# A change to a kernel

A Trainium2 kernel in raw Bass. Each change is traced through the code before it is run; then its result is given, and at the end why.

## The kernel

This version passes the check below. Parts that the changes do not touch are left out, as marked.

~~~python
from contextlib import ExitStack
import concourse.bass as bass
from concourse import mybir
P = 128
QUAD = 32
T = 512
ALU = mybir.AluOpType
ACT = mybir.ActivationFunctionType
AXIS_X = mybir.AxisListType.X
F32 = mybir.dt.float32
F32R = mybir.dt.float32r
I32 = mybir.dt.int32
M4, M5, M2, M3, M1, M7, M6 = range(7)
# ... lines 14 to 23 stand in the diff
    ZERO_POINT = 7.5
    RING6 = 6
    FIRST = [("U", 0), ("U", 1), ("D", 0, 0), ("D", 0, 1), ("U", 2), ("U", 3), ("D", 1, 0), ("D", 1, 1),
             ("U", 4), ("U", 5), ("D", 2, 0), ("D", 2, 1), ("U", 6), ("U", 7), ("D", 3, 0), ("D", 3, 1)]
    MIDDLE = [("U", 0), ("U", 1), ("U", 2), ("D", 0, 0), ("D", 0, 1), ("U", 3), ("U", 4), ("D", 1, 0), ("D", 1, 1),
              ("U", 5), ("U", 6), ("D", 2, 0), ("D", 2, 1), ("U", 7), ("W", 0), ("W", 1), ("D", 3, 0), ("D", 3, 1)]
    LAST = [("U", 0), ("U", 1), ("U", 2), ("D", 0, 0), ("D", 0, 1), ("U", 3), ("U", 4), ("D", 1, 0), ("D", 1, 1),
            ("U", 5), ("U", 6), ("U", 7), ("D", 2, 0), ("D", 2, 1), ("D", 3, 0), ("D", 3, 1)]
# ... lines 32 to 36 left out
    def slots(s):
        return MIDDLE if s < SBS - 1 else LAST
    def uid(unit):
        return unit[1] if unit[0] == "U" else NP + 2 * unit[1] + unit[2]
    def chain_no(s, unit):
        return UNITS * (s - 1) + [v for v in slots(s) if v[0] != "W"].index(unit)
    MODULATED = [3, 4, 6, 7, 8, 10, 11, 12]
    def x2_set(s, p):
        return p % 2 + (2 if s == SBS - 1 and p >= NP - 2 else 0)
    def up_no(s, p):
        return NP * (s - 1) + p
    def down_no(s, ph, dd):
        return NP * s + 2 * ph + dd
    FIRST_TILE = {("W", 0, 0): 0, ("W", 0, 1): 4}
    for n, unit in enumerate(FIRST):
        FIRST_TILE[unit] = 8 + 4 * n + (8 if n >= 14 else 0)
    FIRST_TILE[("W", 1, 0)], FIRST_TILE[("W", 1, 1)] = 64, 68
    with ExitStack() as ctx:
        base = (nc.sbuf_base + 63) // 64 * 64
        place = {}
# ... lines 57 to 63 stand in the diff
        def sb(name, shape, dt, over, skip=0):
            return nc.alloc_sbuf_tensor_at(name, shape, dt, offset=place[over] + skip)
        x1_lo = sb("x1_lo", [P, 7, 2 * T], F32R, "x1")
        x1_sum = sb("x1_sum", [P, 7, 2 * T], F32, "x1")
        x1_hi = sb("x1_hi", [P, 7, 2 * T], F32R, "x1", 28672)
        x2_place = [("x2", 0), ("x2", 28672), ("x1", 0), ("x1", 28672)]
        x2_hi = [sb(f"x2_hi{v}", [P, 7, T], F32R, over, skip) for v, (over, skip) in enumerate(x2_place)]
        x2_lo = [sb(f"x2_lo{v}", [P, 7, T], F32R, over, skip + 14336) for v, (over, skip) in enumerate(x2_place)]
        x2_sum = [sb(f"x2_sum{v}", [P, 7, T], F32, over, skip + 14336) for v, (over, skip) in enumerate(x2_place)]
        f = [sb(f"f{v}", [P, 4, T], F32, "f", 8192 * v) for v in range(2)]
        fz = sb("fz", [P, 2, 2, T], F32, "f")
        ring = [sb(f"ring{v}", [P, 7, 2, 2 * P], F32R, "ring", 14336 * v) for v in range(2)]
        w2_in_ring = ([sb(f"w2_ring{k}", [P, 2, D], F32R, "ring", 4096 * k) for k in range(3)]
                      + [sb("w2_ring3", [P, 2, D], F32R, "ring", 14336)])
        res = sb("res", [P, KD, 2, T], F32, "res")
        xt = sb("xt", [P, 2, KD, T], F32, "xt")
        xt_lo = sb("xt_lo", [P, 2, KD, T], F32R, "xt")
        xm_hi = sb("xm_hi", [P, KD, T], F32R, "xm_hi")
        s4 = sb("s4", [P, T], F32, "s4")
        c21 = sb("c21", [P, T], F32, "c21")
        gate = sb("gate", [P, KD, BATCH], F32, "gate")
# ... lines 85 to 91 stand in the diff
        b_spare = bias[:, NH + 3 * KD + 2:NH + 3 * KD + 3]
        x1p_hi = sb("x1p_hi", [P, KD, 2, T], F32R, "x1")
        x1p_lo = sb("x1p_lo", [P, KD, 2, T], F32R, "x1", 16384)
        x1p = sb("x1p", [P, KD, 2, T], F32, "x1", 16384)
        made = sb("made", [P, 2, 5, 2, 2 * P], F32R, "x1", 32768)
        made_sum = sb("made_sum", [P, 2, 5, 2, 2 * P], F32, "x1", 32768)
        lora = sb("lora", [P, 2, D], F32R, "x1", 53248)
        lora_up, lora_down = lora[:, 0, :], lora[:, 1, :]
        x2p_hi = sb("x2p_hi", [P, 2, 2, 2, T], F32R, "x2")
        x2p_lo = sb("x2p_lo", [P, 2, 2, 2, T], F32R, "x2", 16384)
        code = [sb(f"code{v}", [P, 1024], I32, "x2", 32768 + 4096 * v) for v in range(2)] + [sb("code2", [P, 1024], I32, "codes2")]
        whole = [sb(f"whole{v}", [P, 1024], F32, "x2", 32768 + 4096 * v) for v in range(2)] + [sb("whole2", [P, 1024], F32, "codes2")]
        scale = [sb(f"scale{v}", [P, 1024], F32, "x2", 40960 + 4096 * v) for v in range(2)] + [sb("scale2", [P, 1024], F32, "s4")]
        plain = [sb("plain0", [P, 2, 1024], F32R, "x2", 49152), sb("plain1", [P, 2, 1024], F32R, "ring", 14336 + 4096)]
        full = f[0]
        wide = sb("wide", [P, NH, P], F32R, "f", 8192)
        raw_tables = sb("raw_tables", [P, 2 * D + NH * P], F32, "res")
        THREE = 3 * QUAD
# ... lines 110 to 117 stand in the diff
        made_w2 = nc.dram_tensor("made_w2", [KD, P, 2 * D], F32, kind="Internal").ap()
# ... lines 119 to 125 stand in the diff
        code_loaded = [sem(f"code_loaded{v}") for v in range(3)]
        scales_copied, first_scales_copied, w3_loaded = sem("scales_copied"), sem("first_scales_copied"), sem("w3_loaded")
        scale_loaded = [sem(f"scale_loaded{v}") for v in range(3)]
        res_loaded, out_stored = sem("res_loaded"), sem("out_stored")
        w_loaded = [[sem(f"w_loaded{v}_{o}") for o in range(7)] for v in range(2)]
        w2_loaded = [sem(f"w2_loaded{k}") for k in range(KD)]
        w2_stored = sem("w2_stored")
        plain_stored = [sem(f"plain_stored{v}") for v in range(2)]
        made_stored = [sem(f"made_stored{v}") for v in range(2)]
        gate_ready, gate_done, bias_done = sem("gate_ready"), sem("gate_done"), sem("bias_done")
        w2_cast, w2_split, tab_cast, tab_split = sem("w2_cast"), sem("w2_split"), sem("tab_cast"), sem("tab_split")
        x_summed, x_gated, x_shifted = sem("x_summed"), sem("x_gated"), sem("x_shifted")
        x_mod_dve, x_mod_act, x_hi_done, x_split = sem("x_mod_dve"), sem("x_mod_act"), sem("x_hi_done"), sem("x_split")
        w_step, z_ready, z_done = sem("w_step"), sem("z_ready"), sem("z_done")
        x1_summed, x1_hi_done, x1_split = sem("x1_summed"), sem("x1_hi_done"), sem("x1_split")
        x1p_hi_done, x1p_split = sem("x1p_hi_done"), sem("x1p_split")
        dequantized, lora_ready, whole_done = sem("dequantized"), sem("lora_ready"), sem("whole_done")
        plain_hi, plain_split = sem("plain_hi"), sem("plain_split")
        made_summed, made_hi, made_split = sem("made_summed"), sem("made_hi"), sem("made_split")
        tile_done, full_done, x2p_hi_done, x2p_split = (
            sem("tile_done"), sem("full_done"), sem("x2p_hi_done"), sem("x2p_split"))
        prod = [sem(f"prod{o}") for o in range(7)]
        s4_done, e_done, c21_done, t_done = sem("s4_done"), sem("e_done"), sem("c21_done"), sem("t_done")
        relu_done, q_up_done, q_down_done = sem("relu_done"), sem("q_up_done"), sem("q_down_done")
        res_done, res_fixed, res_summed = sem("res_done"), sem("res_fixed"), sem("res_summed")
        x2_summed, x2_hi_done, x2_split = ([sem(f"{name}{v}") for v in range(2)] for name in ("x2_summed", "x2_hi_done", "x2_split"))
# ... lines 152 to 160 left out
        def wait_bank(eng, bank, s, n):
            if n >= 2:
                before, s0 = slots(s)[n - 2], s
# ... lines 164 to 170 left out
            else:
                before, s0 = slots(s - 1)[16 + n], s - 1
            if before[0] == "W":
                eng.wait_ge(z_done, 8 * (s0 + 1) + 4 * before[1] + bank + 1)
            elif before[0] == "D":
                eng.wait_ge(res_done, 4 * down_no(s0, before[1], before[2]) + (1, 2, 3, 4)[bank])
            elif bank == BB:
                eng.wait_ge(q_up_done, up_no(s0, before[1]) + 1)
            else:
                eng.wait_ge(relu_done, 4 * up_no(s0, before[1]) + (1, 2, 3, 4)[bank])
# ... lines 181 to 186 left out
        def occupant_done(eng, s, n, o):
            if n >= 2 or s > 1:
                before, s0 = (slots(s)[n - 2], s) if n >= 2 else (slots(s - 1)[16 + n], s - 1)
                if before[0] != "W":
                    eng.wait_ge(prod[o], chain_no(s0, before) + 1)
                elif before[1] == 0:
                    if o < 6:
                        wait_step(eng, s0 + 1, KD + o // 2)
                    else:
                        eng.wait_ge(prod[o], chain_no(s0, slots(s0)[n - 4]) + 1)
                elif o < 2:
                    wait_step(eng, s0 + 1, 2 * KD - 1)
                else:
                    eng.wait_ge(prod[o], chain_no(s0, slots(s0)[n - 4]) + 1)
# ... lines 201 to 209 left out
        block = ctx.enter_context(nc.Block())
        @block.sync
        def _(sp):
            def load_x(s, t):
                j, k = divmod(t, KD)
                if s > 0:
# ... lines 216 to 221 stand in the diff
                sp.dma_start(code[u % 3][:], codes[uid(FIRST[u])]).then_inc(code_loaded[u % 3], 16)
            def load_scale(u):
                if u >= 3:
                    sp.wait_ge(dequantized, u - 3 + 1)
                rows = made_s[uid(FIRST[u])].rearrange("h c v -> (h c) v").unsqueeze(1)
                sp.dma_start(scale[u % 3][:], rows.to_broadcast([2 * COPIES, P // 2 // COPIES, 1024])).then_inc(scale_loaded[u % 3], 16)
            def copy_scales(units, copied):
                n = units.stop - units.start
                sp.dma_start(made_s[units], scales[units].unsqueeze(2).to_broadcast([n, 2, COPIES, 1024])).then_inc(copied, 16)
            def store_plain(u):
                sp.wait_ge(plain_split, u + 1)
                for h in range(2):
                    for a in range(2):
                        part = plain[u % 2][:, h, :].rearrange("p (i q a c) -> p i q a c", i=2, q=2, a=2)[:, a, :, a, :]
                        dest = made_w[uid(FIRST[u]), 5 + a, :, 2 * P * h:2 * P * h + 2 * P].rearrange("p (q c) -> p q c", q=2)
                        sp.dma_start(dest, part.bitcast(F32)).then_inc(plain_stored[u % 2], 16)
            def store_made(u):
                sp.wait_ge(made_split, u + 1)
                sp.dma_start(made_w[uid(FIRST[u]), 0:5].rearrange("c p v -> p c v"),
                             made[:, u % 2].rearrange("p c h v -> p c (h v)").bitcast(F32)).then_inc(made_stored[u % 2], 16)
            def load_unit(s, n):
                unit = slots(s)[n]
                for o in range(7):
                    occupant_done(sp, s, n, o)
                    sp.dma_start(ring[n % 2][:, o].rearrange("p h v -> p (h v)").bitcast(F32),
                                 made_w[uid(unit), W_PLACE[o]]).then_inc(w_loaded[n % 2][o], 16)
            def load_w2(s):
                for k, (n, o) in enumerate(((12, M5), (12, M3), (12, M7), (13, M5))):
                    sp.wait_ge(prod[o], chain_no(s, slots(s)[n]) + 1)
                    sp.dma_start(w2_in_ring[k][:].rearrange("p h v -> p (h v)").bitcast(F32),
                                 made_w2[k]).then_inc(w2_loaded[k], 16)
            def load_res(s):
                sp.dma_start(res[:].rearrange("p k j t -> p k (j t)"), x[s]).then_inc(res_loaded, 16)
            def store_out(s, dd):
# ... lines 256 to 264 stand in the diff
            sp.dma_start(raw_tables[0:THREE, 0:2 * D + T], tables[:, 0:2 * D + T]).then_inc(tables_loaded, 16)
            load_x(0, 5)
            load_x(0, 7)
            load_codes(0)
            load_x(0, 6)
            sp.wait_ge(first_scales_copied, 16)
# ... lines 271 to 273 left out
            copy_scales(slice(2, UNITS), scales_copied)
            sp.dma_start(raw_tables[0:THREE, 2 * D + T:], tables[:, 2 * D + T:]).then_inc(rest_loaded, 16)
            load_codes(2)
            sp.wait_ge(scales_copied, 16)
            load_scale(2)
            sp.wait_ge(w2_split, KD)
            for k in range(KD):
                sp.dma_start(made_w2[k], w2_in_ring[k][:].rearrange("p h v -> p (h v)").bitcast(F32)).then_inc(w2_stored, 16)
            load_scale(3)
            for u in range(UNITS):
                if u + 4 < UNITS:
# ... lines 285 to 291 stand in the diff
                if 2 <= u < 10:
                    load_x(1, u - 2)
                store_made(u)
            for v in range(2):
                sp.wait_ge(plain_stored[v], 64 * (UNITS // 2))
                sp.wait_ge(made_stored[v], 16 * (UNITS // 2))
            sp.wait_ge(w2_stored, 16 * KD)
            for s in range(1, SBS):
                for n, unit in enumerate(slots(s)):
# ... lines 301 to 307 left out
                    if n == 2:
                        sp.wait_ge(out_stored, 64 * s)
                        load_res(s)
                    if s < SBS - 1 and n < 8:
                        load_x(s + 1, n)
            s = SBS - 1
# ... lines 314 to 321 stand in the diff
                j, k = divmod(t, KD)
                act.wait_ge(x_gated, gate_no(s, t))
                if s == 0 and t == ON_ACT[0]:
                    act.wait_ge(gate_done, KD + 1)
                for b in range(PER):
                    part = xt[:, j, k, b * SEQ:(b + 1) * SEQ]
                    batch = 2 * PER * s + PER * j + b
                    done = act.activation(part, part, ACT.Identity, bias=gated[:, t, b:b + 1],
                                          scale=gate_n[:, k, batch:batch + 1])
                done.then_inc(x_mod_act, 1)
            def x_high(s, t):
                j, k = divmod(t, KD)
                if s == 0 and t in ON_DVE:
                    act.wait_ge(x_mod_dve, ON_DVE.index(t) + 1)
                else:
                    act.wait_ge(x_mod_act, gate_no(s, t))
                if 8 * s + t >= KD:
                    wait_step(act, *divmod(8 * s + t - KD, 8))
                act.copy(xm_hi[:, k, :], xt[:, j, k, :]).then_inc(x_hi_done, 1)
            def w2_high(k):
                act.wait_ge(w2_raw[k], 16)
                act.copy(w2_in_ring[k][:, 0, :], raw_w2[:, k, :]).then_inc(w2_cast, 1)
            def z_tile(s, j, m, bank):
                act.wait_ge(z_ready, 8 * s + 4 * j + m + 1)
                if s == 0:
                    dest = x1p[:, m, j, :]
                elif m // 2 == j:
                    dest = x1_sum[:, X_PLACE[M5 if j else M2], (m % 2) * T:(m % 2 + 1) * T]
                else:
                    dest = fz[:, m // 2, m % 2, :]
                    if s == 1:
                        act.wait_ge(x2p_split, 4 * NP)
                    else:
                        act.wait_ge(x2_split[0], 5 * (up_no(s - 1, NP - 2) // 2) + 5)
                act.activation(dest, ps[bank][:], ACT.Relu, bias=b2[:, m:m + 1]).then_inc(z_done, 1)
            def x1_high(s, place, needs):
# ... lines 358 to 365 left out
                act.copy(x1_hi[:, place, :], x1_sum[:, place, :]).then_inc(x1_hi_done, 1)
# ... lines 367 to 371 left out
            def x1p_high(j, m):
                act.wait_ge(z_done, 4 * j + m + 2)
                act.copy(x1p_hi[:, m:m + 2, j, :], x1p[:, m:m + 2, j, :]).then_inc(x1p_hi_done, 1)
            def plain_high(u):
# ... lines 376 to 379 left out
                act.copy(plain[u % 2][:, 0, :], whole[u % 3][:]).then_inc(plain_hi, 1)
            def made_high(u):
                act.wait_ge(made_summed, 4 * u + 4)
                act.copy(made[:, u % 2, :, 0, :], made_sum[:, u % 2, :, 1, :]).then_inc(made_hi, 1)
            def full_tile(u, t):
# ... lines 385 to 391 left out
                act.activation(full[:, r % 4, :], ps[tile % RING6][:], ACT.Relu,
                               bias=b_up[:, p + NP * a:p + NP * a + 1]).then_inc(full_done, 1)
                act.wait_ge(full_done, r + 1)
                if p >= 2 and t == 0:
                    act.wait_ge(tile_done, 4 * FIRST.index(("D", p // 2 - 1, 1)) + 4)
                act.copy(x2p_hi[:, p % 2, a, j, :], full[:, r % 4, :]).then_inc(x2p_hi_done, 1)
            def keep_m4(s, n):
                ci = chain_no(s, slots(s)[n])
                act.wait_ge(prod[M4], ci + 1)
                if ci >= 1:
                    act.wait_ge(e_done, ci)
                act.copy(s4[:], ps[4 * (n % 2) + BA][:]).then_inc(s4_done, 1)
            def keep_c21(s, n):
                ui = up_no(s, slots(s)[n][1])
                act.wait_ge(prod[M2], chain_no(s, slots(s)[n]) + 1)
                if ui >= 1:
                    act.wait_ge(q_up_done, ui)
                act.copy(c21[:], ps[4 * (n % 2) + BA][:]).then_inc(c21_done, 1)
            def relu(s, n, bank):
# ... lines 411 to 420 left out
                act.wait_ge(prod[(M2, M3, M7, M6)[bank]], chain_no(s, unit) + 1)
                a = bank in (BA, BQ)
                act.activation(f[p % 2][:, (3, 0, 2, 1)[bank], :], ps[4 * (n % 2) + bank][:], ACT.Relu,
                               bias=b_up[:, p + NP * a:p + NP * a + 1]).then_inc(relu_done, 1)
            def pass_c11(s, n):
                unit = slots(s)[n]
                act.wait_ge(prod[M1], chain_no(s, unit) + 1)
                wait_bank(act, BQ, s, n)
                act.copy(ps[4 * (n % 2) + BQ][:], ps[4 * (n % 2) + BP][:]).then_inc(q_down_done, 1)
            def free_place(s, p, o):
                if x2_set(s, p) >= 2:
                    act.wait_ge(prod[M6], chain_no(s, ("U", NP - 1)) + 1)
                elif p >= 2:
                    act.wait_ge(prod[o], chain_no(s, ("D", p // 2 - 1, 1)) + 1)
                elif s > 1:
                    act.wait_ge(prod[o], chain_no(s - 1, ("D", 3, 1)) + 1)
                else:
                    act.wait_ge(tile_done, 4 * UNITS)
            def x2_high(s, p, step):
                v, z, ui = p % 2, x2_set(s, p), up_no(s, p)
                if step == 0:
                    act.wait_ge(x2_summed[v], 4 * (ui // 2) + 1)
                    free_place(s, p, M4)
                    act.copy(x2_hi[z][:, 1, :], x2_sum[z][:, 1, :]).then_inc(x2_hi_done[v], 1)
                elif step == 1:
                    act.wait_ge(relu_done, 4 * ui + 4)
                    free_place(s, p, M2)
                    act.copy(x2_hi[z][:, 5:7, :], f[v][:, 1:3, :]).then_inc(x2_hi_done[v], 1)
                elif step == 2:
                    act.wait_ge(x2_summed[v], 4 * (ui // 2) + 2)
                    free_place(s, p, M3)
                    act.copy(x2_hi[z][:, 0, :], x2_sum[z][:, 0, :]).then_inc(x2_hi_done[v], 1)
                elif step == 3:
                    act.wait_ge(x2_summed[v], 4 * (ui // 2) + 3)
                    free_place(s, p, M1)
                    act.copy(x2_hi[z][:, 4, :], x2_sum[z][:, 4, :]).then_inc(x2_hi_done[v], 1)
                else:
# ... lines 458 to 469 stand in the diff
                act.activation(gate[:, k, :], ps[4 + k][:, 0:BATCH], ACT.Relu, bias=b3[:, k:k + 1]).then_inc(gate_done, 1)
            gate_tile(0)
            w2_high(0)
            x_high(0, 0)
            for k in range(1, KD):
                gate_tile(k)
# ... lines 476 to 479 left out
            x_high(0, 1)
            w2_high(2)
            x_high(0, 2)
            w2_high(3)
            x_high(0, 3)
            x_modulate(0, 4)
            x_high(0, 4)
            act.wait_ge(tables_loaded, 16)
            act.copy(lora_flat, raw_lora).then_inc(tab_cast, 1)
            z_tile(0, 0, 0, 0)
            z_tile(0, 0, 1, 1)
            x_high(0, 5)
            act.copy(wide_flat[:, 0:T], raw_wide[:, 0:T]).then_inc(tab_cast, 1)
            x_modulate(0, 7)
            x_high(0, 6)
            z_tile(0, 0, 2, 2)
            z_tile(0, 0, 3, 3)
            x_high(0, 7)
# ... lines 498 to 516 stand in the diff
                    x1_high(1, X_PLACE[M2], (z_done, 10))
                    for m in range(KD):
                        z_tile(1, 1, m, (68 + m) % RING6)
                    x1_high_late(1)
                if u < 14:
                    plain_high(u + 1)
                    if unit[0] == "U":
# ... lines 524 to 527 left out
                    if u >= 12:
                        x_high(1, 2 * (u - 12))
                        x_high(1, 2 * (u - 12) + 1)
# ... lines 531 to 534 left out
            for s in range(1, SBS):
                last = s == SBS - 1
                before = None if s == 1 else (s - 1, 17)
                for n, unit in enumerate(slots(s)):
                    was = slots(before[0])[before[1]] if before else ("",)
                    if was[0] == "D":
# ... lines 541 to 595 left out
                    if unit[0] == "W":
                        for m in range(KD):
                            z_tile(s + 1, unit[1], m, 4 * (n % 2) + m)
# ... lines 599 to 604 left out
                        x2_high(s, n // 2, 0)
                    if n in (5, 9) or n == 13 and not last:
                        x2_high(s, (n - 1) // 2, 4)
                    if not last and n in (8, 10):
                        x_high(s + 1, {8: 0, 10: 2}[n])
                        x_high(s + 1, {8: 1, 10: 3}[n])
# ... lines 611 to 622 stand in the diff
                pool.tensor_tensor(to[:, 2], w[:, 0, :, 0, :], w[:, 1, :, 1, :], ALU.add).then_inc(made_summed, 1)
                pool.tensor_tensor(to[:, 3], w[:, 0, :, 1, :], w[:, 0, :, 0, :], ALU.subtract).then_inc(made_summed, 1)
                pool.tensor_tensor(to[:, 4], w[:, 1, :, 0, :], w[:, 1, :, 1, :], ALU.subtract).then_inc(made_summed, 1)
        @block.vector
        def _(dve):
            def w2_low(k):
# ... lines 629 to 631 left out
            def lora_low():
                rows = slice(2 * QUAD, 3 * QUAD)
                dve.wait_ge(tab_cast, 1)
                dve.tensor_tensor(lora_flat[rows, :], raw_lora[rows, :], lora_flat[rows, :].bitcast(F32), ALU.subtract).then_inc(tab_split, 1)
            def wide_low(part, casts):
                rows = slice(QUAD, 2 * QUAD)
                dve.wait_ge(tab_cast, casts)
                dve.tensor_tensor(wide_flat[rows, part], raw_wide[rows, part], wide_flat[rows, part].bitcast(F32),
                                  ALU.subtract).then_inc(tab_split, 1)
            def x_sum(s, t):
                j, k = divmod(t, KD)
                dve.wait_ge(x_loaded[t], 16 * s + 16)
                dve.tensor_reduce(sums[:, t, :], xt[:, j, k, :].rearrange("p (b n) -> p b n", n=SEQ), AXIS_X, ALU.add).then_inc(x_summed, 1)
            def x_gate(s, t):
# ... lines 646 to 650 left out
                dve.tensor_tensor(gated[:, t, :], sums[:, t, :], gate[:, k, batch:batch + PER], ALU.mult).then_inc(x_gated, 1)
            def x_shift(t):
# ... lines 653 to 655 left out
                dve.scalar_tensor_tensor(out=part, in0=part, scalar=float(SEQ),
                                         in1=sums[:, t, :].unsqueeze(2).to_broadcast([P, PER, SEQ]),
                                         op0=ALU.mult, op1=ALU.add).then_inc(x_shifted, 1)
# ... lines 659 to 669 left out
            def x1p_low(j, m):
                dve.wait_ge(x1p_hi_done, 2 * j + m // 2 + 1)
                dve.tensor_tensor(x1p_lo[:, m:m + 2, j, :], x1p[:, m:m + 2, j, :], x1p_hi[:, m:m + 2, j, :].bitcast(F32),
                                  ALU.subtract).then_inc(x1p_split, 1)
            def dequantize(u):
                dve.wait_ge(code_loaded[u % 3], 16 * (u // 3) + 16)
                dve.wait_ge(scale_loaded[u % 3], 16 * (u // 3) + 16)
                dve.scalar_tensor_tensor(out=whole[u % 3][:], in0=code[u % 3][:], scalar=-ZERO_POINT, in1=scale[u % 3][:],
                                         op0=ALU.add, op1=ALU.mult).then_inc(dequantized, 1)
            def add_lora(u):
                dve.wait_ge(dequantized, u + 1)
                for i in range(2):
                    part = whole[u % 3][:, T * i:T * i + T]
                    dve.wait_ge(lora_ready, 2 * u + i + 1)
                    dve.tensor_tensor(part, part, ps[6 + i][:], ALU.add).then_inc(whole_done, 1)
# ... lines 685 to 699 left out
            def add_plain(u, t):
                _, ph, dd = FIRST[u]
# ... lines 702 to 704 left out
                to = res[:, dd + 2 * a, j, :]
                if ph == 0:
                    dve.wait_ge(res_loaded, 16)
                    dve.scalar_tensor_tensor(out=to, in0=ps[tile % RING6][:], scalar=b_down[:, dd + 2 * a:dd + 2 * a + 1], in1=to,
                                             op0=ALU.add, op1=ALU.add).then_inc(res_done, 1)
                else:
                    dve.tensor_tensor(to, ps[tile % RING6][:], to, ALU.add).then_inc(res_done, 1)
# ... lines 712 to 738 left out
            def share(s, n):
                ci = chain_no(s, slots(s)[n])
                dve.wait_ge(prod[M5], ci + 1)
                dve.wait_ge(s4_done, ci + 1)
                wait_bank(dve, BP, s, n)
                dve.tensor_tensor(ps[4 * (n % 2) + BP][:], s4[:], ps[4 * (n % 2) + BB][:], ALU.subtract).then_inc(e_done, 1)
            def less_c21(s, n):
                ui = up_no(s, slots(s)[n][1])
                dve.wait_ge(prod[M1], chain_no(s, slots(s)[n]) + 1)
                dve.wait_ge(c21_done, ui + 1)
                dve.tensor_tensor(c21[:], ps[4 * (n % 2) + BP][:], c21[:], ALU.subtract).then_inc(t_done, 1)
            def begin_c22(s, n):
# ... lines 751 to 754 left out
                dve.tensor_tensor(ps[4 * (n % 2) + BQ][:], ps[4 * (n % 2) + BB][:], c21[:], ALU.add).then_inc(q_up_done, 1)
            def fix_c22(s, dd):
                to = res[:, dd + 2, 1, :]
                dve.wait_ge(res_loaded, 16 * s + 16)
                dve.tensor_tensor(to, to, res[:, dd, 1, :], ALU.subtract).then_inc(res_fixed, 1)
                dve.wait_ge(res_fixed, 4 * (s - 1) + 2 * dd + 1)
                dve.tensor_tensor(to, to, res[:, dd + 2, 0, :], ALU.add).then_inc(res_fixed, 1)
            def add_res(s, n, bank):
                unit = slots(s)[n]
                _, ph, dd = unit
                dve.wait_ge(prod[(M2, M3, M7, M6)[bank]], chain_no(s, unit) + 1)
                a, j = ((1, 0), (0, 1), (0, 0), (1, 1))[bank]
                to = res[:, dd + 2 * a, j, :]
                if ph == 0:
                    dve.wait_ge(res_fixed, 4 * (s - 1) + 2 * dd + 2)
                    column = b_c22[:, dd:dd + 1] if bank == BQ else b_down[:, dd + 2 * a:dd + 2 * a + 1]
                    dve.scalar_tensor_tensor(out=to, in0=ps[4 * (n % 2) + bank][:], scalar=column, in1=to,
                                             op0=ALU.add, op1=ALU.add).then_inc(res_done, 1)
                else:
                    if ph == 3 and bank == BQ:
                        dve.wait_ge(res_summed, 4 * (s - 1) + 2 * dd + 2)
                    dve.tensor_tensor(to, ps[4 * (n % 2) + bank][:], to, ALU.add).then_inc(res_done, 1)
            def finish_c22(s, dd):
                to = res[:, dd + 2, 1, :]
                dve.wait_ge(res_done, 4 * down_no(s, 3, dd) + 2)
                dve.tensor_tensor(to, to, res[:, dd, 1, :], ALU.add).then_inc(res_summed, 1)
                dve.wait_ge(res_summed, 4 * (s - 1) + 2 * dd + 1)
                dve.tensor_tensor(to, to, res[:, dd + 2, 0, :], ALU.subtract).then_inc(res_summed, 1)
            def free_place(s, p, o):
                if x2_set(s, p) >= 2:
                    dve.wait_ge(prod[M6], chain_no(s, ("U", NP - 1)) + 1)
                elif p >= 2:
                    dve.wait_ge(prod[o], chain_no(s, ("D", p // 2 - 1, 1)) + 1)
                elif s > 1:
                    dve.wait_ge(prod[o], chain_no(s - 1, ("D", 3, 1)) + 1)
# ... lines 790 to 794 left out
            def x2_total(s, p, step):
# ... lines 796 to 803 left out
                elif step == 2:
                    dve.tensor_tensor(x2_sum[z][:, 4, :], c11, c22, ALU.add).then_inc(x2_summed[v], 1)
                else:
                    dve.tensor_tensor(x2_sum[z][:, 2:4, :], f[v][:, 2:4, :], f[v][:, 0:2, :], ALU.add).then_inc(x2_summed[v], 1)
# ... lines 808 to 846 left out
            wide_low(slice(0, T), 2)
            x_low(0, 6)
            dequantize(0)
            x_low(0, 7)
            add_lora(0)
            x1p_low(0, 0)
# ... lines 853 to 863 stand in the diff
                if u == 14:
                    for t in range(KD, 2 * KD):
                        x_low(1, t)
                    plain_low(15)
                    made_low(14)
                    made_low(15)
                    x1_total(1, 0)
                    x1_low(1, M4, 1)
                    x1_totals_late(1)
                    x1_lows_early(1)
                if u < 14:
# ... lines 875 to 880 stand in the diff
                if u < 14:
                    dequantize(u + 2)
                if 12 <= u < 14:
                    x_low(1, 2 * (u - 12))
                    x_low(1, 2 * (u - 12) + 1)
                if u < 14:
# ... lines 887 to 892 left out
            for s in range(1, SBS):
                last = s == SBS - 1
                before = None if s == 1 else (s - 1, 17)
                for n, unit in enumerate(slots(s)):
                    was = slots(before[0])[before[1]] if before else ("",)
                    if was[0] == "U":
                        less_c21(*before)
                        begin_c22(*before)
# ... lines 901 to 999 left out
                        x1_lows_late(s + 1)
                    before = (s, n)
            finish_c22(SBS - 1, 1)
            to = res[:, 3, 1, :]
            dve.wait_ge(q_down_done, down_no(SBS - 1, 3, 1) - 8 + 1)
            dve.wait_ge(res_summed, 4 * (SBS - 2) + 4)
# ... lines 1006 to 1012 stand in the diff
                pe.matmul(dest, w_hi, a_hi, start=start, stop=False, skip_group_check=True)
                pe.matmul(dest, w_hi, a_lo, start=False, stop=False, skip_group_check=True)
                return pe.matmul(dest, w_lo, a_hi, start=False, stop=stop, skip_group_check=True)
            def w_tiles(s, j, k, bank_of):
                if s == 0 and j == 0 and k < KD - 1:
                    passes = ((x_hi_done, w2_cast, w2_in_ring[k][:, 0], xm_hi[:, k, :]),
                              (x_hi_done, w2_split, w2_in_ring[k][:, 1], xm_hi[:, k, :]),
                              (x_split, w2_split, w2_in_ring[k][:, 0], xt_lo[:, j, k, :]))
                    for n, (x_ready, w_ready, still, moving) in enumerate(passes):
                        pe.wait_ge(x_ready, k + 1)
                        pe.wait_ge(w_ready, k + 1)
                        for m in range(KD):
                            mm = pe.matmul(ps[bank_of(m)][:], still[:, m * P:(m + 1) * P], moving, start=k == 0 and n == 0,
# ... lines 1026 to 1033 left out
                for m in range(KD):
                    if k == 0:
                        if s < 2:
                            tile = (64 if s else 0) + 4 * j + m
                            if tile >= RING6:
                                pe.wait_ge(*tile_freed(tile - RING6))
# ... lines 1040 to 1048 left out
            def low_rank(u):
# ... lines 1050 to 1055 left out
                for i in range(2):
                    if u >= 1:
                        pe.wait_ge(whole_done, 2 * (u - 1) + i + 1)
                    for q in range(2):
# ... lines 1060 to 1063 left out
                        else:
                            _, ph, dd = unit
# ... lines 1066 to 1070 left out
            def plain_unit(u):
# ... lines 1072 to 1074 left out
                for t in range(4):
                    j, a = divmod(t, 2)
                    tile = FIRST_TILE[unit] + t
                    pe.wait_ge(*tile_freed(tile - RING6))
                    if unit[0] == "U" and unit[1] == 0:
                        pe.wait_ge(x1p_split, 2 * j + 2)
# ... lines 1081 to 1093 left out
            def product(s, n, o, bank, start):
# ... lines 1095 to 1099 left out
                for q in range(2):
# ... lines 1101 to 1108 left out
                    mm = three_passes(ps[4 * v + bank][:], w[:, 0], w[:, 1], high, low, start and q == 0, q == 1)
                mm.then_inc(prod[o], 1)
# ... lines 1111 to 1115 left out
            def middle(s, n):
                ci = chain_no(s, slots(s)[n])
# ... lines 1118 to 1121 left out
                product(s, n, M1, BP, False)
            def tail(s, n):
                unit = slots(s)[n]
                if unit[0] == "U":
                    pe.wait_ge(t_done, up_no(s, unit[1]) + 1)
                    product(s, n, M7, BP, False)
                    pe.wait_ge(q_up_done, up_no(s, unit[1]) + 1)
                    product(s, n, M6, BQ, False)
                else:
# ... lines 1131 to 1137 stand in the diff
                for k in range(KC):
                    mm = pe.matmul(ps[4 + m][:, 0:BATCH], raw_w3[:, m, k, :], raw_cond[:, k, :],
                                   start=(k == 0), stop=(k == KC - 1))
                mm.then_inc(gate_ready, 1)
            for j in range(2):
                for k in range(KD):
                    w_tiles(0, j, k, lambda m: (4 * j + m) % RING6)
                    if j == 1 and k in (1, KD - 1):
                        low_rank(k // 2)
            for u in range(UNITS):
                if u == 14:
                    for j in range(2):
                        for k in range(KD):
                            w_tiles(1, j, k, lambda m: (64 + 4 * j + m) % RING6)
                plain_unit(u)
            before = None
            for s in range(1, SBS):
                for n, unit in enumerate(slots(s)):
# ... lines 1156 to 1159 left out
                    if before:
                        tail(*before)
                    if unit[0] == "W":
                        for k in range(1, KD):
                            w_tiles(s + 1, unit[1], k, lambda m: 4 * (n % 2) + m)
                        before = None
                    else:
                        middle(s, n)
                        before = (s, n)
            n = len(LAST) - 1
            wait_bank(pe, BQ, SBS - 1, n)
            product(SBS - 1, n, M6, BQ, True)
            pe.wait_ge(q_down_done, down_no(SBS - 1, 3, 1) - 8 + 1)
            product(SBS - 1, n, M7, BP, False)
def kernel(**inputs):
# ... lines 1175 to 1178 left out
    batch, seq, d = a["x"].shape
    hidden = a["ffn_w_up_q"].shape[0]
    kd, nh = d // P, hidden // P
    blocks = batch * seq // (2 * T)
    rank = a["ffn_w_up_lora_a"].shape[1]
    def tiles(w):
        return w.reshape(-1, P, w.shape[1]).transpose(1, 0, 2)
    def column(b):
        return b.reshape(-1, P).T
    def by_quadrant(w, first):
        out = np.zeros((P, w.shape[1]), np.float32)
        for q in range(3):
            out[q * QUAD + first:q * QUAD + first + w.shape[0]] = w
        return out
    codes = np.concatenate([
        a["ffn_w_up_q"].reshape(2, 8, P, 2, 2, P).transpose(1, 5, 3, 4, 0, 2).reshape(8, P, 1024),
        a["ffn_w_down_q"].reshape(2, 2, P, 2, 4, 2, P).transpose(4, 1, 6, 3, 5, 0, 2).reshape(8, P, 1024)])
    scales = np.concatenate([
        a["ffn_w_up_scale"].reshape(2, 8, P, 2, 2, 2).transpose(1, 5, 3, 4, 0, 2).reshape(8, 2, 1024),
        a["ffn_w_down_scale"].reshape(2, 2, P, 2, 4, 2, 2).transpose(4, 1, 6, 3, 5, 0, 2).reshape(8, 2, 1024)])
    wide = by_quadrant(a["ffn_w_up_lora_b"], 0)
    for q in range(3):
        wide[q * QUAD + rank:q * QUAD + 2 * rank] = a["ffn_w_down_lora_a"].T
# ... lines 1202 to 1211 stand in the diff
    }
    nc = bacc.Bacc("TRN2", target_bir_lowering=False, num_devices=1)
    sent, args = {}, []
    for name, value in arrays.items():
        value = np.ascontiguousarray(value)
        sent[f"in_{name}"] = value
        args.append(nc.dram_tensor(f"in_{name}", value.shape, mybir.dt.from_np(value.dtype), kind="ExternalInput").ap())
    shape = (blocks, P, kd, 2 * T)
    args.append(nc.dram_tensor("out", shape, F32, kind="ExternalOutput").ap())
    adaln_ffn(nc, *args)
    got = run_bass_kernel_spmd(nc, [sent], core_ids=[0]).results[0]["out"]
    return np.ascontiguousarray(got.reshape(shape).transpose(0, 3, 2, 1)).reshape(batch, seq, d)
~~~

## The check

Each version is built for the chip and then run in the instruction-level simulator with its race detector on. The run must end, and the outputs must be finite and agree with the reference within bounds. A version can fail by a data race, a semaphore race, a deadlock, NaN or inf, wrong values, a read of memory that it has not written, or a refusal by the build. The simulator fills memory that was never written with NaN and refuses most reads of bytes that still belong to an earlier tile.

## Change 1, to the kernel above

~~~diff
--- before.py
+++ after.py
@@ -14,10 +14,11 @@
 W_PLACE = {M5: 0, M2: 1, M1: 2, M6: 3, M7: 4, M3: 5, M4: 6}
 X_PLACE = {M3: 0, M4: 1, M6: 2, M7: 3, M1: 4, M5: 5, M2: 6}
 BA, BB, BP, BQ = range(4)
-def adaln_ffn(nc, x, cond, w3, w2, biases, codes, scales, tables, out):
+def adaln_ffn(nc, x, small, w2, codes, scales, tables, out):
     SBS, _, KD, _ = x.shape
-    KC, BATCH = cond.shape[1], cond.shape[2]
-    D = KD * P
+    D, BATCH = KD * P, SBS * 2 * T // 64
+    COLUMNS = 16 + 3 * KD + 4
+    KC = (small.shape[1] - COLUMNS) // (BATCH + D)
     NP, NH, SEQ = 8, 16, 64
     PER = T // SEQ
     UNITS = 16
@@ -57,7 +58,7 @@
         at = base
         for name, size in [("x1", 57344), ("x2", 57344), ("ring", 28672), ("f", 16384), ("res", 16384), ("xt", 16384),
                            ("xm_hi", 8192), ("s4", 2048), ("c21", 2048), ("gate", 2 * 4 * KD * BATCH),
-                           ("sums", 4 * 2 * 8 * PER), ("bias", 4 * (biases.shape[1] + 4)), ("codes2", 4096)]:
+                           ("sums", 4 * 2 * 8 * PER), ("bias", 4 * COLUMNS), ("codes2", 4096 + 512)]:
             place[name] = at
             at += (size + 63) // 64 * 64
         ctx.enter_context(nc.sbuf_tensor("arena", [P, (at - nc.sbuf_base + 3) // 4 + 2], F32))
@@ -85,7 +86,8 @@
         gate_n = sb("gate_n", [P, KD, BATCH], F32, "gate", 4 * KD * BATCH)
         sums = sb("sums", [P, 8, PER], F32, "sums")
         gated = sb("gated", [P, 8, PER], F32, "sums", 4 * 8 * PER)
-        bias = sb("bias", [P, biases.shape[1] + 4], F32, "bias")
+        small_in = sb("small_in", [P, small.shape[1]], F32, "bias")
+        bias = sb("bias", [P, COLUMNS], F32, "bias")
         b_up, b_down = bias[:, 0:NH], bias[:, NH:NH + KD]
         b2, b3 = bias[:, NH + KD:NH + 2 * KD], bias[:, NH + 2 * KD:NH + 3 * KD]
         b_c22 = bias[:, NH + 3 * KD:NH + 3 * KD + 2]
@@ -110,8 +112,9 @@
         lora_flat, raw_lora = lora[0:THREE].rearrange("p v d -> p (v d)"), raw_tables[0:THREE, 0:2 * D]
         wide_flat, raw_wide = wide[0:THREE].rearrange("p h c -> p (h c)"), raw_tables[0:THREE, 2 * D:2 * D + NH * P]
         raw_w2 = sb("raw_w2", [P, KD, D], F32, "x2")
-        raw_w3 = sb("raw_w3", [P, KD, KC, P], F32, "x2", 8192)
-        raw_cond = sb("raw_cond", [P, KC, BATCH], F32, "x2", 12288)
+        raw_cond = small_in[:, COLUMNS:COLUMNS + KC * BATCH].rearrange("p (k b) -> p k b", k=KC)
+        raw_w3 = small_in[:, COLUMNS + KC * BATCH:].rearrange("p (m k c) -> p m k c", m=KD, k=KC)
+        first_columns = COLUMNS + KC * BATCH + KC * P
         made_w = nc.dram_tensor("made_w", [UNITS, 7, P, 4 * P], F32, kind="Internal").ap()
         COPIES = 8
         made_s = nc.dram_tensor("made_s", [UNITS, 2, COPIES, 1024], F32, kind="Internal").ap()
@@ -119,7 +122,7 @@
         ps = [ctx.enter_context(nc.psum_tensor(f"ps{b}", [P, T], F32)) for b in range(8)]
         def sem(name):
             return ctx.enter_context(nc.semaphore(name))
-        cond_loaded, bias_loaded, tables_loaded = sem("cond_loaded"), sem("bias_loaded"), sem("tables_loaded")
+        small_loaded, tables_loaded = sem("small_loaded"), sem("tables_loaded")
         rest_loaded = sem("rest_loaded")
         x_loaded = [sem(f"x_loaded{t}") for t in range(8)]
         w2_raw = [sem(f"w2_raw{k}") for k in range(KD)]
@@ -216,6 +219,8 @@
                     wait_step(sp, s - 1, t)
                 sp.dma_start(xt[:, j, k, :], x[s, :, k, j * T:(j + 1) * T]).then_inc(x_loaded[t], 16)
             def load_codes(u):
+                if u == 2:
+                    sp.wait_ge(gate_ready, KD)
                 if u >= 3:
                     sp.wait_ge(made_summed, 4 * (u - 3) + 4)
                     sp.wait_ge(plain_split, u - 3 + 1)
@@ -256,9 +261,8 @@
                 sp.wait_ge(res_done, 4 * down_no(s, 3, dd) + 4)
                 for a in range(2):
                     sp.dma_start(out[s, :, dd + 2 * a, :], res[:, dd + 2 * a].rearrange("p j t -> p (j t)")).then_inc(out_stored, 16)
-            sp.dma_start(raw_w3[:, 0], w3[:, 0]).then_inc(cond_loaded, 16)
             load_x(0, 0)
-            sp.dma_start(raw_w3[:, 1:KD], w3[:, 1:KD]).then_inc(w3_loaded, 16)
+            sp.dma_start(small_in[:, first_columns:], small[:, first_columns:]).then_inc(w3_loaded, 16)
             for t in range(1, 5):
                 load_x(0, t)
             copy_scales(slice(0, 2), first_scales_copied)
@@ -285,7 +289,7 @@
                     load_scale(u + 4)
                 if u + 3 < UNITS:
                     load_codes(u + 3)
-                if u == 0:
+                if u == 1:
                     sp.wait_ge(tab_split, 3)
                     load_res(0)
                 store_plain(u)
@@ -314,8 +318,9 @@
             for dd in range(2):
                 for t, (a, j) in enumerate(((1, 0), (0, 1)) + (((1, 1), (0, 0)) if dd else ((0, 0), (1, 1)))):
                     sp.wait_ge(res_done, 4 * down_no(s, 3, dd) + t + 1)
-                    sp.dma_start(out[s, :, dd + 2 * a, j * T:(j + 1) * T], res[:, dd + 2 * a, j, :]).then_inc(out_stored, 16)
-            sp.wait_ge(out_stored, 64 * (SBS - 1) + 128)
+                    width = T // 2 if (dd, t) == (1, 3) else T
+                    sp.dma_start(out[s, :, dd + 2 * a, j * T:j * T + width], res[:, dd + 2 * a, j, 0:width]).then_inc(out_stored, 16)
+            sp.wait_ge(out_stored, 64 * (SBS - 1) + 128 + 16)
         @block.scalar
         def _(act):
             def x_modulate(s, t):
@@ -458,12 +463,10 @@
                     act.wait_ge(x2_summed[v], 4 * (ui // 2) + 4)
                     free_place(s, p, M6)
                     act.copy(x2_hi[z][:, 2:4, :], x2_sum[z][:, 2:4, :]).then_inc(x2_hi_done[v], 1)
-            act.dma_start(raw_cond[:], cond[:]).then_inc(cond_loaded, 16)
+            act.dma_start(small_in[:, 0:first_columns], small[:, 0:first_columns]).then_inc(small_loaded, 16)
             for k in range(KD):
                 act.dma_start(raw_w2[:, k, :], w2[:, k, :]).then_inc(w2_raw[k], 16)
-                if k == 0:
-                    act.dma_start(bias[:, 0:biases.shape[1]], biases[:]).then_inc(bias_loaded, 16)
-            act.wait_ge(bias_loaded, 16)
+            act.wait_ge(small_loaded, 16)
             act.activation(b_spare, b3[:, 0:1], ACT.Relu).then_inc(bias_done, 1)
             def gate_tile(k):
                 act.wait_ge(gate_ready, k + 1)
@@ -498,19 +501,22 @@
             x1p_high(0, 0)
             x1p_high(0, 2)
             plain_high(0)
-            act.wait_ge(rest_loaded, 16)
-            act.copy(wide_flat[:, T:], raw_wide[:, T:]).then_inc(tab_cast, 1)
             for m in range(KD):
                 z_tile(0, 1, m, (4 + m) % RING6)
                 if m % 2:
                     x1p_high(1, m - 1)
+            act.wait_ge(rest_loaded, 16)
+            act.copy(wide_flat[:, T:], raw_wide[:, T:]).then_inc(tab_cast, 1)
             for u, unit in enumerate(FIRST):
                 if u == 14:
-                    for t in range(KD, 2 * KD):
+                    for t in range(KD, 2 * KD - 1):
                         x_high(1, t)
+                    z_tile(1, 0, 0, 64 % RING6)
+                    z_tile(1, 0, 1, 65 % RING6)
+                    x_high(1, 2 * KD - 1)
+                    z_tile(1, 0, 2, 66 % RING6)
+                    z_tile(1, 0, 3, 67 % RING6)
                     plain_high(15)
-                    for m in range(KD):
-                        z_tile(1, 0, m, (64 + m) % RING6)
                     made_high(14)
                     made_high(15)
                     x1_high(1, X_PLACE[M4], (x1_summed, 1))
@@ -611,12 +617,16 @@
                     before = (s, n)
             act.wait_ge(prod[M1], chain_no(SBS - 1, LAST[-1]) + 1)
             act.copy(s4[:], ps[4 * (before[1] % 2) + BP][:]).then_inc(q_down_done, 1)
+            act.wait_ge(res_done, 4 * (down_no(SBS - 1, 3, 1) + 1) + 1)
+            act.dma_start(out[SBS - 1, :, 1, T // 2:T], res[:, 1, 0, T // 2:T]).then_inc(out_stored, 16)
         @block.gpsimd
         def _(pool):
             for u in range(UNITS):
                 w = whole[u % 3][:].rearrange("p (i q a c) -> p i q a c", i=2, q=2, a=2)
                 to = made_sum[:, u % 2, :, 1, :].rearrange("p v (q c) -> p v q c", q=2)
                 pool.wait_ge(whole_done, 2 * u + 2)
+                if u == 0:
+                    pool.wait_ge(x1p_split, KD)
                 if u >= 2:
                     pool.wait_ge(made_stored[u % 2], 16 * (u // 2))
                 pool.tensor_tensor(to[:, 0:2].rearrange("p a q c -> p q a c"), w[:, 0], w[:, 1], ALU.add).then_inc(made_summed, 1)
@@ -853,11 +863,10 @@
             x1p_low(0, 2)
             plain_low(0)
             dequantize(1)
-            dve.wait_ge(bias_loaded, 16)
+            dve.wait_ge(small_loaded, 16)
             dve.scalar_tensor_tensor(out=b_c22, in0=b_down[:, 2:4], scalar=2.0, in1=b_down[:, 0:2], op0=ALU.mult,
                                      op1=ALU.subtract).then_inc(bias_done, 1)
             add_lora(1)
-            wide_low(slice(T, NH * P), 3)
             x1p_low(1, 0)
             x1p_low(1, 2)
             for u, unit in enumerate(FIRST):
@@ -875,6 +884,8 @@
                     plain_low(u + 1)
                 evacuate(u, 0)
                 evacuate(u, 1)
+                if u == 0:
+                    wide_low(slice(T, NH * P), 3)
                 if 4 <= u < 12:
                     x_sum(1, u - 4)
                     x_gate(1, u - 4)
@@ -1006,7 +1017,10 @@
             dve.tensor_tensor(to, to, s4[:], ALU.add).then_inc(res_summed, 1)
             dve.wait_ge(res_summed, 4 * (SBS - 2) + 5)
             add_res(*before, BQ)
-            add_res(*before, BP)
+            to, from_bank = res[:, 1, 0, :], ps[4 * (before[1] % 2) + BP]
+            dve.wait_ge(prod[M7], chain_no(SBS - 1, LAST[-1]) + 1)
+            for half in (slice(0, T // 2), slice(T // 2, T)):
+                dve.tensor_tensor(to[:, half], from_bank[:, half], to[:, half], ALU.add).then_inc(res_done, 1)
         @block.tensor
         def _(pe):
             def three_passes(dest, w_hi, w_lo, a_hi, a_lo, start, stop):
@@ -1131,7 +1145,7 @@
                     pe.wait_ge(q_down_done, down_no(s, unit[1], unit[2]) - 8 + 1)
                     product(s, n, M7, BP, False)
                     product(s, n, M6, BQ, False)
-            pe.wait_ge(cond_loaded, 32)
+            pe.wait_ge(small_loaded, 16)
             for m in range(KD):
                 if m == 1:
                     pe.wait_ge(w3_loaded, 16)
@@ -1202,10 +1216,11 @@
     wide = wide.reshape(P, 2, nh // 2, P).transpose(0, 2, 1, 3).reshape(P, hidden)
     arrays = {
         "x": a["x"].reshape(blocks, 2 * T, kd, P).transpose(0, 3, 2, 1),
-        "cond": tiles(a["cond_1024"].T),
-        "w3": tiles(a["cond_W3"]).reshape(P, -1, kd, P).transpose(0, 2, 1, 3),
+        "small": np.concatenate([
+            *(column(a[n]) for n in ("ffn_b_up", "ffn_b_down", "cond_b2", "cond_b3")), np.zeros((P, 4), np.float32),
+            tiles(a["cond_1024"].T).reshape(P, -1),
+            tiles(a["cond_W3"]).reshape(P, -1, kd, P).transpose(0, 2, 1, 3).reshape(P, -1)], 1),
         "w2": tiles(a["cond_W2"]),
-        "biases": np.concatenate([column(a[n]) for n in ("ffn_b_up", "ffn_b_down", "cond_b2", "cond_b3")], 1),
         "codes": codes,
         "scales": scales,
         "tables": np.concatenate([by_quadrant(a["ffn_w_up_lora_a"].T, 0), by_quadrant(a["ffn_w_down_lora_b"], rank), wide], 1)[:3 * QUAD],
~~~

### Trace

**Step 1. Inventory, in diff order.**
- Signature: `w3`, `cond` and `biases` merge into `small`. `BATCH`, `COLUMNS` and `KC` are derived.
- Arena: `bias` becomes `4 * COLUMNS`; `codes2` grows by 512 bytes.
- `small_in` is laid from `bias` on. `raw_cond` and `raw_w3` become views of it; `first_columns` is new.
- `small_loaded` replaces `cond_loaded` and `bias_loaded`.
- `load_codes(2)` waits `gate_ready >= KD`.
- SP loads the tail of `small` under `w3_loaded`.
- `load_res(0)` moves from u=0 to u=1.
- The last output tile is stored in halves; the final `out_stored` target rises by 16.
- ACT: one load for the first columns; the `rest_loaded` wait and third `tab_cast` move behind the `z_tile(0,1,*)`; u=14 is reordered; a final half store is added.
- Pool: u=0 waits `x1p_split >= KD`.
- DVE: waits `small_loaded`; second `wide_low` moves into u=0; the final BP add is split.
- PE: waits `small_loaded`. Host: packs `small`.

**Step 2. Shapes and host packing.** KD is 4 (M and bank loops), so `COLUMNS` = 16+12+4 = 32: 28 biases and 4 zeros. The width is 32 + KC·BATCH + KC·D, so the `KC` formula divides exactly. BATCH = SBS·1024/64, which is batch at SEQ 64. The w3 part is flattened from [P, kd, KC, P], matching `"p (m k c)"`; cond from [P, KC, batch], matching `"p (k b)"`. `first_columns` ends after m=0 of w3. Dictionary order x, small, w2, codes, scales, tables matches the signature.

**Step 3. Does `small_in` leave the arena?** The old layout put `raw_w3` at 8192 and `raw_cond` at 12288, so KC·2048 ≤ 4096 and KC ≤ 2. With KC=2 and BATCH=64, `small_in` takes 4·(32+128+1024) = 4736 bytes, and bias + codes2 give 128+4608 = 4736. It fits exactly. The real BATCH is not printed.
Arena at BATCH=64: 57344·2 + 28672 + 16384·3 + 8192 + 2048·2 + 2048 + 512 + 128 + 4608 = 212096. The Trainium skill (SBUF) gives about 208 KiB usable, 212992 bytes. About 900 bytes remain, less the alignment, the few spare words and `sbuf_base`, which is not printed. It is tight without being shown to overflow.

**Step 4. Are gate operands overwritten early?** `code[2]` starts at `codes2`, 128 bytes into `small_in`, exactly at `raw_cond`. Its writer, `load_codes(2)`, waits `gate_ready` 4. PE increments that on the last matmul of each m, after `small_loaded` 16 and, from m=1, `w3_loaded` 16. So both input DMAs have landed and all four reads are done. `whole[2]` follows through `code_loaded[2]`. The gate matmuls wait on nothing SP issues after this point, so no cycle forms.

**Step 5. Bias bytes.** The DMA now also covers columns 28 to 31. `b_spare` is written after `act.wait_ge(small_loaded, 16)`, and `b_c22` after DVE's same wait. Neither can be overwritten by the load.

**Step 6. Moved table work.** `tab_cast` still counts lora 1, first part 2, rest 3; DVE's third split waits 3. Does ACT's later cast block anything? The `z_tile(0,1,*)` need PE's second half of w tiles, where `low_rank(0)` sits; its needs come from the earlier splits. Can `low_rank(1)` wait on the third split? The passing DVE order had `add_lora(1)`, which needs `lora_ready` from `low_rank(1)`, before that split, so such a wait would already have deadlocked. Later `low_rank` calls lie inside `plain_unit`, whose lines are left out. If one preceded tile 1 of `plain_unit(0)` and waited `tab_split` 3, a cycle with `evacuate(0, 1)` would arise. By the block mapping, 512 columns of `wide` serve U0, U1 and D(0,*), so the rest is first needed at unit 4. The exact wait is not visible.

**Step 7. `load_res(0)` at u=1.** SP first passes `load_scale(5)` (`dequantized` 3, DVE u=0), `load_codes(4)` (`made_summed` 8, from `add_lora(1)`; `plain_split` 2, DVE u=0), and u=0's stores. Then `tab_split` 3 comes from DVE u=0. The first consumer of `res_loaded` is the D unit at u=2. DVE u=1 needs codes 3 and scales 3, both issued by SP no later than u=0. The `res` bytes hold `raw_tables`; the third split covers its last read, and the ACT casts precede it through `tab_cast`.

**Step 8. Pool wait.** `x1p_split` reaches 4 by the four `x1p_low` calls before DVE's loop. None of the DVE work before them waits on `made_summed`. ACT's `x1p_high` calls also precede `made_high`. This closes.

**Step 9. ACT u=14.** Order is x_high 4,5,6, z 0,1, x_high 7, z 2,3, `plain_high(15)`. `x_high(1,7)` waits step (1,3); z 0 and 1 wait `z_ready` 9 and 10, produced by that same k=3 group. That group needs `x_hi` only through t=3. z 0,1 write `x1_sum` place 6, bytes 24576–28672, over `x1p_lo`. Its last reader is `plain_unit(13)`, earlier on PE, whose matmuls complete in program order by the Trainium skill (TensorE), so `z_ready` covers it. z 2,3 wait `x2p_split` 32, made by DVE before its u=14 block, so the later `plain_high(15)` starves nobody needed. The counts of `x_hi_done` and `z_done` keep their order.

**Step 10. Final halves.** For dd=1, tiles run (1,0), (0,1), (1,1), (0,0): banks BA, BB, BQ, BP. The first BP half makes +4, the second +5. SP stores columns 0:256 on +4; ACT waits `4*(down_no+1)+1`, which is +5, and stores 256:512. The M7 wait replaces that of `add_res`, and res row 1, j=0 is the right target. The halves are disjoint.

**Step 11. `out_stored`.** Earlier blocks give 64·(SBS−1), the tail SP stores 8·16 = 128, ACT 16: equal to the waited total. ACT's increment follows the last `res_done`, so it cannot satisfy an earlier `64 * s` wait. The new store is covered before the kernel ends.

**Step 12. Weighing.** No fault follows from the printed lines. The riskiest new access is `code[2]` landing over `raw_cond` and `raw_w3`, closed by `sp.wait_ge(gate_ready, KD)`. Residual risks are the hidden `tab_split` wait in `low_rank` and the thin SBUF margin. The forecast is a pass.

Verdict before the run: it passes the check (chance of passing: 86 in 100).

### Result

The version read memory that it had not written, or went out of bounds.

~~~text
RuntimeError: Attempt to read data for sbuf tensor bias_84 (id: 42) accessed memory that's potentially conflicting with
  - small_in_83 (line 66, 
~~~

## Trying a fix

The message, cut after `line 66,`, refuses a read of `bias_84` because its bytes conflict with `small_in_83`. Line 66 is the `alloc_sbuf_tensor_at` call in `sb`, which creates both names at `place["bias"]`. The change makes ACT's load write `small_in[:, 0:first_columns]`, whose first 32 columns hold the biases, while `b_up`, `b_down`, `b2` and `b3` are still cut from the separate tensor `bias`. `act.wait_ge(small_loaded, 16)` orders the `b_spare` activation after the load, but its `b3` read uses a tensor that never wrote those bytes; they belong to `small_in`. No semaphore mends that. The declaration `bias = sb(...)` beside the new load is the fault. Writer and readers need one tensor, so `bias` should be a view, as `raw_cond` and `raw_w3` already are. That also covers DVE's `b_down` read for `b_c22`, and every other bias slice, while keeping the packed load.

~~~diff
--- before.py
+++ after.py
@@ -88,5 +88,5 @@
         gated = sb("gated", [P, 8, PER], F32, "sums", 4 * 8 * PER)
         small_in = sb("small_in", [P, small.shape[1]], F32, "bias")
-        bias = sb("bias", [P, COLUMNS], F32, "bias")
+        bias = small_in[:, 0:COLUMNS]
         b_up, b_down = bias[:, 0:NH], bias[:, NH:NH + KD]
         b2, b3 = bias[:, NH + KD:NH + 2 * KD], bias[:, NH + 2 * KD:NH + 3 * KD]
~~~

All bias slices now name the tensor that the load writes, at the same addresses, so no count or space total moves. The remaining risk is `code[2]`, which overwrites `small_in` from byte 128 while the biases stay live. The 32 columns end exactly at byte 128, and the existing `w2_in_ring` over `ring` shows such partial overlaps being used. A later fault in the reordered u=14 work or final halves could still be hidden, so a pass is likely but not certain. Chance of passing: 84 in 100.

The patched version passed the check.

The run confirms that `bias` as a view of `small_in` meets the check, and that the forecast's worry over `code[2]` and a hidden later fault did not come true; the patched version was not run on a chip. The patch only quiets the check: addresses, bytes, instructions and waits stay as they were. It gives up no overlap and keeps the packed load whole.

## Why change 1 failed

The rule comes from the check: bytes last written through one tensor still belong to it, and most reads through another overlapping tensor are refused. In the passing kernel the load went to `bias` itself, so writer and readers shared one name. Both early readers already wait for the full 16, which by the Trainium skill (DMA) means that all data has landed. By the code only the checker objects; no chip run was made.

The trace in hindsight. Step 12 is false where it says "No fault follows from the printed lines", and its forecast of a pass rests on that. The fault was missed at step 5, whose statements on order hold but fall short. It took up only columns 28 to 31 of `bias`, next to the loaded biases, and closed with "Neither can be overwritten by the load". It tested order against the new load, but never asked under which name the loaded values were written, although the two `sb(...)` calls over `"bias"` and the `dma_start` into `small_in` are printed. Step 2 checked the packing and shapes only.

Step 3 gave "about 900 bytes remain"; 212992 − 212096 is 896. Its size for `small_in`, 4736 bytes, agrees with 128 + 4608 at the assumed BATCH of 64. Step 12 named `code[2]` over `raw_cond` and `raw_w3` as the riskiest access. That access writes before it reads under its own name, and it stands unchanged in the patched version. The doubts over `tab_split` and the space margin also stand there and did not fail.

To carry over. When a change redirects a load into a new tensor laid over an old one, check for every remaining reader that the bytes were written through the tensor it reads, not merely at the same address; a view of the new tensor passes where most reads through a second allocation that did not itself write the bytes are refused.
